# Attention scores and row maxima regrouped so that one head fills a PSUM bank, with the probability buffer, its waits and the PE issue order changed to match

A Trainium2 kernel in raw Bass, reviewed for correctness before it was run.

## The reference

~~~python
import numpy as np
import jax
import jax.numpy as jnp
def _softmax(x, axis=-1):
    return jax.nn.softmax(x, axis=axis)
def _gelu(x):
    return jax.nn.gelu(x, approximate=True)
def _silu(x):
    return jax.nn.silu(x)
def _sigmoid(x):
    return jax.nn.sigmoid(x)
def _layernorm(x, axis=-1, eps=1e-05):
    m = jnp.mean(x, axis=axis, keepdims=True)
    v = jnp.var(x, axis=axis, keepdims=True)
    return (x - m) / jnp.sqrt(v + eps)
def _scatter_add(tgt, idx, src, axis=0):
    return tgt.at[idx].add(src)
def _segment_sum(src, seg, n):
    return jax.ops.segment_sum(src, seg, n)
kernel_name = 'mk_seq_postln_d1_jaxref_r8_c1433a'
def setup_inputs(seed: int=0):
    np.random.seed(seed)
    _w = jnp.asarray
    def _L0_attn_setup():
        import jax, jax.numpy as jnp
        import numpy as np
        B, S, D_IN = (2, 256, 128)
        H, D_HID = (16, 128)
        HD = D_HID // H
        key = jax.random.key(seed)
        ks = jax.random.split(key, 9)
        s_in = 1.0 / np.sqrt(D_IN)
        s_hid = 1.0 / np.sqrt(D_HID * H)
        return {'x': jax.random.normal(ks[0], (B, S, D_IN), dtype=jnp.float32), 'Wq': jax.random.uniform(ks[1], (D_IN, D_HID), jnp.float32, -s_in, s_in), 'bq': jax.random.uniform(ks[2], (D_HID,), jnp.float32, -s_in, s_in), 'Wk': jax.random.uniform(ks[3], (D_IN, D_HID), jnp.float32, -s_in, s_in), 'bk': jax.random.uniform(ks[4], (D_HID,), jnp.float32, -s_in, s_in), 'Wv': jax.random.uniform(ks[5], (D_IN, D_HID), jnp.float32, -s_in, s_in), 'bv': jax.random.uniform(ks[6], (D_HID,), jnp.float32, -s_in, s_in), 'Wo': jax.random.uniform(ks[7], (D_HID, D_HID), jnp.float32, -s_hid, s_hid), 'bo': jax.random.uniform(ks[8], (D_HID,), jnp.float32, -s_hid, s_hid)}
    _L0_attn_in = _L0_attn_setup()
    def _L0_ffn_setup():
        import jax, jax.numpy as jnp
        import numpy as np
        D_MODEL = 128
        H_SHARED = 256
        H_ROUTED = 128
        N_EXPERTS = 8
        TOP_K = 2
        key = jax.random.key(seed)
        ks = jax.random.split(key, 8)
        B, T = (2, 256)
        sc_d = 1.0 / np.sqrt(D_MODEL)
        sc_hs = 1.0 / np.sqrt(H_SHARED)
        sc_hr = 1.0 / np.sqrt(H_ROUTED)
        return {'x': jax.random.normal(ks[0], (B, T, D_MODEL), dtype=jnp.float32), 'router_w': jax.random.normal(ks[1], (N_EXPERTS, D_MODEL), dtype=jnp.float32) * sc_d, 'router_bias': jnp.zeros((N_EXPERTS,), dtype=jnp.float32), 'sw1': jax.random.normal(ks[2], (D_MODEL, H_SHARED), dtype=jnp.float32) * sc_d, 'sw3': jax.random.normal(ks[3], (D_MODEL, H_SHARED), dtype=jnp.float32) * sc_d, 'sw2': jax.random.normal(ks[4], (H_SHARED, D_MODEL), dtype=jnp.float32) * sc_hs, 'ew1': jax.random.normal(ks[5], (N_EXPERTS, D_MODEL, H_ROUTED), dtype=jnp.float32) * sc_d, 'ew2': jax.random.normal(ks[6], (N_EXPERTS, H_ROUTED, D_MODEL), dtype=jnp.float32) * sc_hr}
    _L0_ffn_in = _L0_ffn_setup()
    _d = {'L0_attn_x': _L0_attn_in['x'], 'L0_attn_Wq': _L0_attn_in['Wq'], 'L0_attn_bq': _L0_attn_in['bq'], 'L0_attn_Wk': _L0_attn_in['Wk'], 'L0_attn_bk': _L0_attn_in['bk'], 'L0_attn_Wv': _L0_attn_in['Wv'], 'L0_attn_bv': _L0_attn_in['bv'], 'L0_attn_Wo': _L0_attn_in['Wo'], 'L0_attn_bo': _L0_attn_in['bo'], 'L0_ffn_router_w': _L0_ffn_in['router_w'], 'L0_ffn_router_bias': _L0_ffn_in['router_bias'], 'L0_ffn_sw1': _L0_ffn_in['sw1'], 'L0_ffn_sw3': _L0_ffn_in['sw3'], 'L0_ffn_sw2': _L0_ffn_in['sw2'], 'L0_ffn_ew1': _L0_ffn_in['ew1'], 'L0_ffn_ew2': _L0_ffn_in['ew2']}
    _x0 = _d['L0_attn_x']
    _d['L0_attn_x'] = jax.random.normal(jax.random.fold_in(jax.random.key(seed), 1), (8, 256, 128), dtype=_x0.dtype)
    del _x0
    return _d
def reference(L0_attn_x, L0_attn_Wq, L0_attn_bq, L0_attn_Wk, L0_attn_bk, L0_attn_Wv, L0_attn_bv, L0_attn_Wo, L0_attn_bo, L0_ffn_router_w, L0_ffn_router_bias, L0_ffn_sw1, L0_ffn_sw3, L0_ffn_sw2, L0_ffn_ew1, L0_ffn_ew2):
    def _L0_attn_ref(x, Wq, bq, Wk, bk, Wv, bv, Wo, bo):
        import jax, jax.numpy as jnp
        import numpy as np
        B, S, D_IN = (2, 256, 128)
        H, D_HID = (16, 128)
        HD = D_HID // H
        b, s, _ = x.shape
        def proj(W, bias):
            return (x @ W + bias).reshape(b, s, H, HD).transpose(0, 2, 1, 3)
        Q, K, V = (proj(Wq, bq), proj(Wk, bk), proj(Wv, bv))
        scale = 1.0 / np.sqrt(HD).astype(np.float32)
        scores = jnp.einsum('bhqd,bhkd->bhqk', Q, K) * scale
        attn = jax.nn.softmax(scores, axis=-1)
        attended = jnp.einsum('bhqk,bhkd->bhqd', attn, V)
        attended = attended.transpose(0, 2, 1, 3).reshape(b, s, D_HID)
        return attended @ Wo + bo
    def _L0_ffn_ref(x, router_w, router_bias, sw1, sw3, sw2, ew1, ew2):
        import jax, jax.numpy as jnp
        import numpy as np
        D_MODEL = 128
        H_SHARED = 256
        H_ROUTED = 128
        N_EXPERTS = 8
        TOP_K = 2
        B, T, C = x.shape
        xf = x.reshape(-1, C)
        shared_out = jax.nn.silu(xf @ sw1) * (xf @ sw3) @ sw2
        s = jax.nn.sigmoid((xf @ router_w.T).astype(jnp.float32))
        sel_scores = s + router_bias.astype(jnp.float32)
        _, topk_idx = jax.lax.top_k(sel_scores, TOP_K)
        s_sel = jnp.take_along_axis(s, topk_idx, axis=1)
        denom = s_sel.sum(axis=1, keepdims=True)
        gates = jnp.where(denom > 1e-09, s_sel / (denom + 1e-09), 1.0 / TOP_K).astype(x.dtype)
        one_hot = jax.nn.one_hot(topk_idx, N_EXPERTS, dtype=x.dtype)
        comb = jnp.einsum('nke,nk->ne', one_hot, gates)
        h = jax.nn.gelu(jnp.einsum('nd,edh->neh', xf, ew1), approximate=False)
        y = jnp.einsum('neh,ehd->ned', h, ew2)
        routed_out = jnp.einsum('ned,ne->nd', y, comb)
        return (shared_out + routed_out).reshape(B, T, C)
    x = L0_attn_x
    x = _layernorm(x + _L0_attn_ref(x, L0_attn_Wq, L0_attn_bq, L0_attn_Wk, L0_attn_bk, L0_attn_Wv, L0_attn_bv, L0_attn_Wo, L0_attn_bo), axis=-1)
    x = _layernorm(x + _L0_ffn_ref(x, L0_ffn_router_w, L0_ffn_router_bias, L0_ffn_sw1, L0_ffn_sw3, L0_ffn_sw2, L0_ffn_ew1, L0_ffn_ew2), axis=-1)
    return x
_drawn_inputs = setup_inputs
def setup_inputs(seed=0):
    import zlib
    import numpy as np
    out = dict(_drawn_inputs(seed))
    spreads = {'L0_ffn_router_bias': (0.0, 0.1)}
    factors = {'L0_attn_Wq': 3.826, 'L0_attn_bq': 8.0, 'L0_attn_Wk': 4.031, 'L0_attn_bk': 8.0}
    for name, (base, spread) in spreads.items():
        noise = np.random.default_rng([zlib.crc32(name.encode()), seed]).standard_normal(out[name].shape)
        drawn = base * np.exp(spread * noise) if base else spread * noise
        out[name] = jnp.asarray(drawn.astype(out[name].dtype))
    for name, factor in factors.items():
        out[name] = (out[name] * factor).astype(out[name].dtype)
    return out
~~~

## The kernel before

This version failed with a data race:

~~~text
PsumBankConflict: PSUM bank conflict (core 0): PE WRITE(max_bank0) and the earlier PE WRITE(max_bank0) both use PSUM bank 2, partitions 0-31, and nothing orders them: the earlier instruction is PE instruction #5 and engine PE is only synchronized with PE instructions through #2. PSUM collision: two Tensor Engine matmuls from different row tiles (stationary operands at SBUF partitions 32 and 0, tiling mode 32x128) write the same PSUM bank quadrant (partitions 0-127 and 0-127) without ordering. The PE array runs different row tiles of one tiling mode concurrently; on trn2 this is NRT error 1004 (PSUM_COLLISION) at 4 or more fp32 columns per matmul and silently wrong sums at 1-2 columns. Order the two with a semaphore wait, or put them on different banks. (neuron-cc's scheduler fences such pairs, in a pass concourse does not run; Tile serializes the accesses to each PSUM bank.)
Prior Instruction I-1971 :  PE Matmult wait:S[first_done]>=2 out=[dt.float32@max_bank0_set+256:[[512, 128], [1, 256]]] in=[dt.float32r@kstack_set+262144:[[8192, 24], [1, 256]], dt.float32r@qstack_set+262144:[[8192, 24], [1, 128]]] start_tensor_calc=True stop_tensor_calc=True tile_size=(32, 128) tile_position=(32, 0) 
[cut]
~~~

Parts that the change does not touch are left out, as marked.

~~~python
from contextlib import ExitStack
import numpy as np
import concourse.bass as bass
from concourse import mybir
F32 = mybir.dt.float32
F32R = mybir.dt.float32r
ALU = mybir.AluOpType
ACT = mybir.ActivationFunctionType
AX = mybir.AxisListType
P = 128
NB, S = 8, 256
H, HD = 16, 8
TOK = NB * S
NTILE = TOK // P
GT = 512
NG = TOK // GT
TPG = GT // P
QT = S // P
NT = 4
HPS = 4
NHALF = NB * NT * QT
NMAX = 3
NE = 8
PIECES = 16
NSH = 2
NU = NSH + NE
NHB = 4
VW = HD + 1
GR = 3 * HD
KROWS = GR + 2
UNITS = [(0, S), (S, S)] + [(g * GT, GT) for g in range(1, NG)]
COPIES = ((1, 0, 0, 0), (0, 0, 1, None))
SCALE = float(np.float32(1.0) / np.sqrt(np.float32(HD)))
EPS = 1e-5
SPLIT = 512 + NE * P
W1, W3, E1, W2, E2, RW = 0, 256, 512, 512 + NE * P, 512 + NE * P + 256, 512 + 2 * NE * P + 256
WCOLS = RW + NE
# ... lines 38 to 40 left out
def lay_out_slots():
# ... lines 42 to 53 left out
    for s in range(NHALF):
        for n, u in enumerate(clumps.get(s, ())):
            slot = Slot(None, m if m < NHALF else None)
            m += 1
            if done < s:
# ... lines 59 to 63 left out
            slots.append(slot)
        slot = at[s] = Slot(s, m if m < NHALF else None)
        m += 1
        while done < s - 1:
# ... lines 68 to 134 left out
    for slot in slots:
        slot.jobs += [("rstd2", n) for kind, n in slot.jobs if kind == "finT"]
    return slots
FIN = [(g, 0, TPG) for g in range(NG - 1)] + [(NG - 1, t, t + TPG // 2) for t in (0, TPG // 2)]
def build_layer(nc, x, x_t, w_attn, w_first, b_first, b_rows, w_ffn, out):
    ctx = ExitStack()
    with ctx:
        def sb(name, shape, dt=F32):
            return ctx.enter_context(nc.sbuf_tensor(name, shape, dt))
        def sem(name):
            return ctx.enter_context(nc.semaphore(name))
        gate_dram = nc.dram_tensor("gate_scratch", (NG, NE, GT), F32, kind="Internal").ap()
        stack_dram = [nc.dram_tensor(f"stack_scratch{i}", (HPS, 4, HD, NT, TOK), F32, kind="Internal").ap() for i in range(2)]
# ... lines 148 to 153 left out
        rw = sb("rw", [P, NE])
        wf_hi = sb("wf_hi", [P, SPLIT], F32R)
        wf_lo = sb("wf_lo", [P, SPLIT], F32R)
        rw_parts = sb("rw_parts", [P, 2, NE], F32R)
        ident = sb("ident", [P, P])
        earlier = sb("earlier", [P, NE, NE])
        minus_half = sb("minus_half", [P, TPG])
        first_cols = sb("first_cols", [P, 2 * NT + 2])
        b1, lo_rows = first_cols[:, 0:2 * NT], first_cols[:, 2 * NT:]
        xs = sb("xs", [P, NTILE, P])
        yt_hi = sb("yt_hi", [P, TOK], F32R)
        yt_lo = sb("yt_lo", [P, TOK], F32R)
        xt = sb("xt", [P, 2, GT])
        qstack = sb("qstack", [P, NT, TOK], F32R)
        kstack = sb("kstack", [P, NT, TOK], F32R)
        stacks = (qstack, kstack)
        gates_mem = sb("gates_mem", [P, 2, NE * GT])
        qk = gates_mem[:, 0, 0:2 * GT].rearrange("p (i t) -> p i t", i=2)
        ones = gates_mem[:, 0, 2 * GT:3 * GT]
        parts = [gates_mem[:, 1, n * 4 * GT:(n + 1) * 4 * GT].rearrange("p (i h t) -> p i h t", i=2, h=2).bitcast(F32R)
                 for n in range(2)]
        v = sb("v", [P, NTILE * H // 2, 3 * VW])
        v_parts = v[:, :, :].rearrange("p n (k w) -> p n k w", k=3)
        top = sb("top", [P, HPS, NT, QT])
        top_parts = sb("top_parts", [P, 2, HPS, 2, NT, QT], F32R)
        top_rows = sb("top_rows", [2 * NT * HPS, 2, S], F32R)
        probs_mem = sb("probs_mem", [P, 4 * HPS * S])
        probs = probs_mem[:, :].rearrange("p (n j) -> p n j", n=4)
        w1 = probs_mem[:, 0:2 * NT * P].rearrange("p (t i d) -> p t i d", t=NT, i=2)
        first_lo = probs_mem[:, 2 * NT * P:2 * NT * P + 4 * S].rearrange("p (n i t) -> p n i t", n=2, i=2)
        first_hi = probs_mem[:, 2 * NT * P + 4 * S:2 * NT * P + 6 * S].rearrange("p (i t) -> p i t", i=2).bitcast(F32R)
        att_raw = sb("att_raw", [P, 2, 2, S])
        rsum = sb("rsum", [P, QT * H // 2, 2])
        att = sb("att", [P, QT, P])
        att_t = sb("att_t", [P, S])
        res1 = sb("res1", [P, QT, P])
        stats1 = sb("stats1", [P, QT, 6])
        mv1 = sb("mv1", [P, QT, 2])
        rstd1 = sb("rstd1", [P, QT])
        expl = sb("expl", [P, TPG, NE])
        sig = sb("sig", [P, TPG, NE])
        sel = sb("sel", [P, TPG, NE])
        diff = sb("diff", [P, TPG, NE, NE])
        tie = sb("tie", [P, TPG, NE, NE])
        rank = sb("rank", [P, TPG, NE])
        mask = sb("mask", [P, TPG, NE])
        picked = sb("picked", [P, TPG, NE])
        den = sb("den", [P, TPG])
        den_ok = sb("den_ok", [P, TPG])
        den_inv = sb("den_inv", [P, TPG])
        equal_share = sb("equal_share", [P, TPG])
        comb = sb("comb", [P, TPG, NE])
        comb_t = sb("comb_t", [NE, 2, S])
        act_out = sb("act_out", [P, 2, GT])
# ... lines 208 to 213 left out
        ring = [ctx.enter_context(nc.psum_tensor(f"ring{i}", [P, 512], F32)) for i in range(2)]
        max_bank = [ctx.enter_context(nc.psum_tensor(f"max_bank{i}", [P, 512], F32)) for i in range(NMAX)]
        pv_bank = ctx.enter_context(nc.psum_tensor("pv_bank", [P, 512], F32))
        misc_bank = ctx.enter_context(nc.psum_tensor("misc_bank", [P, 512], F32))
        sum_bank = ctx.enter_context(nc.psum_tensor("sum_bank", [P, 512], F32))
        first_bank = [ring[0], ring[1], pv_bank, ring[0]]
        acc_bank = [sum_bank, sum_bank, max_bank[0], sum_bank]
        xt_loaded = [sem(f"xt_loaded{u}") for u in range(len(UNITS))]
        x_loaded, wa_loaded, brow_loaded, rw_loaded, wf_loaded = (
# ... lines 223 to 232 left out
        max_scores, max_taken, top_split = sem("max_scores"), sem("max_taken"), sem("top_split")
        scores_made, probs_made, pv_made, pv_taken = sem("scores_made"), sem("probs_made"), sem("pv_made"), sem("pv_taken")
        misc_made, misc_act, misc_dve = sem("misc_made"), sem("misc_act"), sem("misc_dve")
        dve_chain, pool_chain = sem("dve_chain"), sem("pool_chain")
# ... lines 237 to 245 left out
        slots = lay_out_slots()
        last_max = max(n for n, slot in enumerate(slots) if slot.m is not None)
        first_sum = min(n for n, slot in enumerate(slots) if ("down", 0) in slot.jobs)
        TAKER = {"k": "act", "q": "act", "v": "act", "bo": "dve", "shift": "act", "norm": "dve", "attT": "act", "wo": "dve",
                 "yT": "dve", "router": "act", "combT": "act", "third": "hid", "finT": "dve"}
        def taker(u):
            return "dve" if u in (("k", 1), ("q", 1)) else TAKER[u[0]]
        uses, bank_of, before = [], {}, {}
        latest = {}
        for n, slot in enumerate(slots):
            banks = [misc_bank, sum_bank] if n < first_sum else [misc_bank] if n <= last_max else [misc_bank] + max_bank[1:]
            for kind, u in slot.jobs:
                use = ("third", u) if kind == "unit" and u % NU < NSH else (kind, u)
                if use[0] not in TAKER:
                    continue
                bank = banks[len(uses) % len(banks)]
                before[use], bank_of[use], latest[bank.name] = latest.get(bank.name), bank, use
                uses.append(use)
                if bank is sum_bank:
                    last_in_sum = use
        made = {u: i + 1 for i, u in enumerate(uses)}
        taken = {u: sum(taker(w) == taker(u) for w in uses[:i + 1]) for i, u in enumerate(uses)}
        staged = [u for u in uses if u[0] in ("q", "k")]
        ring_uses = []
        for slot in slots:
            if slot.s is not None:
                ring_uses += [("scores", 2 * slot.s), ("scores", 2 * slot.s + 1)]
            ring_uses += [job for job in slot.jobs if job[0] == "unit"]
        ring_at = {use: n for n, use in enumerate(ring_uses)}
        def ring_of(use):
            return ring[ring_at[use] % 2]
        def misc_of(u):
            return bank_of[u]
        def hid_count(u):
            return u + 1
        def wait_taken(eng, u):
            if taker(u) == "hid":
                eng.wait_ge(hid_made, hid_count(u[1]))
            else:
                eng.wait_ge({"act": misc_act, "dve": misc_dve}[taker(u)], taken[u])
        def wait_bank(eng, u):
            if before[u] is not None:
                wait_taken(eng, before[u])
            elif made[u] - 1 and bank_of[u] in max_bank:
                eng.wait_ge(max_taken, 2 * NHALF)
        def wait_fetched(eng, u):
            eng.wait_ge(stack_loaded[u], 32)
        def wait_stored(eng, u):
            for i in range(2):
                eng.wait_ge(stack_stored[u][i], 16 * 4)
        def unit_of(b):
            return b if b < 2 else 1 + b // 2
        def link(eng, chain, count, ins):
            count[0] += 1
            ins.then_inc(chain, 1)
            eng.wait_ge(chain, count[0])
        def tokens(g):
            return slice(g * GT, (g + 1) * GT)
        def tiles(g):
            return slice(g * TPG, (g + 1) * TPG)
        block = ctx.enter_context(nc.Block())
        @block.sync
        def _(sp):
# ... lines 309 to 319 left out
            for slot in slots:
                for kind, n in slot.jobs:
# ... lines 322 to 326 left out
                    if kind == "store":
                        u, i = n
                        (t0, size), k = UNITS[u], staged.index(("qk"[i], u))
                        for c, part in enumerate(COPIES[i]):
                            if part is None:
                                sp.wait_ge(ones_set, 1)
                                src = ones[:, 0:size]
                            else:
                                src = parts[(u - 1) % 2][:, i, part, 0:size].bitcast(F32)
                                if not part:
                                    sp.wait_ge(qk_hi_made, k + 1)
                                elif u == 1:
                                    wait_taken(sp, ("qk"[i], u))
                                else:
                                    sp.wait_ge(qk_lo_made, k - 1)
                            dst = stack_dram[i][:, c, :, :, t0:t0 + size].rearrange("j d t s -> j (d t) s")
# ... lines 343 to 349 left out
                    if kind == "shift":
                        wait_taken(sp, (kind, n))
                        for j in range(HPS):
                            sp.dma_start(qstack[32 * j + GR:32 * j + KROWS, :, n * S:(n + 1) * S].bitcast(F32),
                                         top_rows[8 * j:8 * j + 8, n % 2, :].bitcast(F32)).then_inc(shift_loaded[n % 2], 16)
                    if kind == "load w":
# ... lines 356 to 360 left out
                    if kind == "load gates":
                        if n == 0:
                            sp.wait_ge(qk_lo_made, len(staged) - 2)
                        if n < 2:
                            for u in range(1, len(UNITS)):
                                wait_stored(sp, u)
                        else:
                            sp.wait_ge(hid_made, hid_count((n - 2) * NU + NU - 1))
                        for i in range(2):
# ... lines 370 to 457 left out
                        pool.wait_ge(route_dve, 3 * n + 2)
                        chain(pool.tensor_scalar(mask[:, :, :], rank[:, :, :], 1.5, None, ALU.is_lt))
                        pool.tensor_tensor(picked[:, :, :], mask[:, :, :], sig[:, :, :], ALU.mult).then_inc(route_pool, 1)
                    if kind == "route5":
                        pool.wait_ge(route_dve, 3 * n + 3)
                        chain(pool.tensor_scalar(den_ok[:, :], den[:, :], 1e-9, None, ALU.is_gt))
                        chain(pool.tensor_scalar(equal_share[:, :], den_ok[:, :], -0.5, 0.5, ALU.mult, ALU.add))
                        chain(pool.tensor_tensor(den_inv[:, :], den_inv[:, :], den_ok[:, :], ALU.mult))
                        chain(pool.tensor_tensor(picked[:, :, :], picked[:, :, :],
                                                 den_inv[:, :, None].to_broadcast([P, TPG, NE]), ALU.mult))
                        chain(pool.tensor_tensor(mask[:, :, :], mask[:, :, :],
                                                 equal_share[:, :, None].to_broadcast([P, TPG, NE]), ALU.mult))
                        if n:
                            pool.wait_ge(misc_made, made["combT", 2 * n - 1])
                        pool.tensor_tensor(comb[:, :, :], picked[:, :, :], mask[:, :, :], ALU.add).then_inc(route_pool, 1)
        @block.scalar
        def _(act):
            cols = w_first.rearrange("p (t i d) -> p t i d", t=NT, i=2)
            act.dma_start(w1[:, 0, :, :], cols[:, 0, :, :]).then_inc(w1_loaded[0], 16)
            act.dma_start(first_cols[:, :], b_first).then_inc(first_cols_loaded, 16)
            act.dma_start(w1[:, 1:, :, :], cols[:, 1:, :, :]).then_inc(w1_loaded[1], 16)
            act.dma_start(wa_all[:, :], w_attn).then_inc(wa_loaded, 16)
            act.dma_start(rw[:, :], w_ffn[:, RW:]).then_inc(rw_loaded, 16)
            for slot in slots:
                s = slot.s
                if s is not None:
                    if s >= 4:
                        act.wait_ge(pv_made, s - 3)
                    for r in range(2):
                        act.wait_ge(scores_made, 2 * s + r + 1)
                        nc.scalar.activation(probs[:, s % 4, r * 512:(r + 1) * 512], ring_of(("scores", 2 * s + r))[:, :],
                                             ACT.Exp, scale=SCALE).then_inc(probs_made, 1)
                for p in slot.pv:
                    if p % 4 == 3:
                        act.wait_ge(pv_made, p + 1)
                        n = p // 4
                        if n >= 4:
                            act.wait_ge(misc_made, made["norm", n // 2 - 2])
                        nc.scalar.copy(att_raw[:, n // 2 % 2, n % 2, :], pv_bank[:, 0:S]).then_inc(pv_taken, 1)
                for kind, b in slot.jobs:
                    if TAKER.get(kind) == "act" or kind == "yT":
                        act.wait_ge(misc_made, made[kind, b])
                    if kind in TAKER:
                        misc = misc_of((kind, b))
                    if kind == "first":
                        bank = first_bank[b]
                        act.wait_ge(first_proj, b + 1)
                        if b == 0:
                            act.wait_ge(first_cols_loaded, 16)
                        if b:
                            act.wait_ge(first_lo_made, 2 * b)
                        for i in range(2):
                            nc.scalar.activation(first_hi[:, i, :], bank[:, i * S:(i + 1) * S], ACT.Identity,
                                                 bias=b1[:, i * NT + b:i * NT + b + 1]).then_inc(first_hi_made, 1)
                        act.wait_ge(first_hi_made, 2 * b + 2)
                        if b >= 2:
                            act.wait_ge(first_done, 2 * (b - 1))
                        for i in range(2):
                            nc.scalar.activation(first_lo[:, b % 2, i, :], first_hi[:, i, :].bitcast(F32), ACT.Identity,
                                                 scale=lo_rows[:, i:i + 1]).then_inc(first_lo_made, 1)
                    if kind in ("q", "k"):
                        i, n = "qk".index(kind), UNITS[b][1]
                        if staged.index((kind, b)) == 0:
                            act.wait_ge(wa_loaded, 16)
                        if b >= 3:
                            wait_stored(act, b - 2)
                        nc.scalar.activation(parts[(b - 1) % 2][:, i, 0, 0:n], misc[:, 0:n], ACT.Identity,
                                             bias=bqkv[:, i:i + 1]).then_inc(qk_hi_made, 1)
                        if b >= 3:
                            act.wait_ge(qk_lo_made, staged.index((kind, b - 1)) - 1)
                        if b >= 2:
                            nc.scalar.activation(qk[:, i, :], misc[:, :], ACT.Identity, bias=bqkv[:, i:i + 1]).then_inc(misc_act, 1)
# ... lines 530 to 533 left out
                    if kind == "shift":
                        if b >= 2:
                            act.wait_ge(shift_loaded[b % 2], 16 * HPS * (b // 2))
                        nc.scalar.copy(top_rows[:, b % 2, :], misc[0:2 * NT * HPS, 0:S]).then_inc(misc_act, 1)
                    if kind == "attT":
                        nc.scalar.copy(att_t[:, :], misc[:, 0:S]).then_inc(misc_act, 1)
                    if kind == "yT":
                        nc.scalar.copy(yt_hi[:, b * S:(b + 1) * S], misc[:, 0:S]).then_inc(yt_hi_made, 1)
                    if kind == "router":
                        if b % 2 == 0 and b:
                            act.wait_ge(route_dve, 3 * (b // 2) - 2)
                        nc.scalar.activation(expl[:, QT * (b % 2):QT * (b % 2) + QT, :],
                                             misc[:, 0:QT * NE].rearrange("p (t e) -> p t e", e=NE), ACT.Exp,
                                             scale=-1.0).then_inc(misc_act, 1)
                    if kind == "combT":
                        if b >= 2:
                            act.wait_ge(gate_stored[b % 2], 16 * (b // 2))
                        nc.scalar.copy(comb_t[:, b % 2, :], misc[0:NE, 0:S]).then_inc(misc_act, 1)
                    if kind == "unit":
                        act.wait_ge(up_made, b + 1)
                        if b >= 2:
                            act.wait_ge(hid_made, hid_count(b - 2))
                        bank = ring_of((kind, b))
                        if b % NU < NSH:
                            nc.scalar.activation(act_out[:, b % 2, :], bank[:, :], ACT.Tanh, scale=0.5).then_inc(act_made, 1)
                        else:
                            nc.scalar.activation(act_out[:, b % 2, :], bank[:, :], ACT.Gelu).then_inc(act_made, 1)
                    if kind == "accT":
                        g, t0, t1 = FIN[b]
                        if t0 == 0:
                            act.wait_ge(down_made, NU * (g + 1))
                            if g:
                                act.wait_ge(misc_made, made["finT", g - 1])
                        c = slice(t0 * P, t1 * P)
                        nc.scalar.copy(acc_t[:, c], acc_bank[g][:, c]).then_inc(acc_taken, 1)
        @block.vector
        def _(dve):
            cnt = [0]
            def chain(ins):
                link(dve, dve_chain, cnt, ins)
            for slot in slots:
                if slot.m is not None:
                    m = slot.m
                    (b, t), qt = divmod(m // 2, NT), m % 2
                    if b and m % 8 == 0:
                        dve.wait_ge(top_split, b)
                    for r in range(2):
                        dve.wait_ge(max_scores, 2 * m + r + 1)
                        dve.tensor_reduce(top[:, 2 * r:2 * r + 2, t, qt],
                                          max_bank[(2 * m + r) % NMAX][:, :].rearrange("p (h k) -> p h k", h=2),
                                          AX.X, ALU.max).then_inc(max_taken, 1)
                    if m % 8 == 7:
                        dve.wait_ge(max_taken, 2 * m + 2)
                        if b >= 2:
                            dve.wait_ge(misc_made, made["shift", b - 2])
                        tops = top[:, :, :, :].rearrange("p j t q -> p j (t q)")
                        hi, lo = (top_parts[:, b % 2, :, n, :, :].rearrange("p j t q -> p j (t q)") for n in range(2))
                        chain(dve.tensor_scalar(hi, tops, -1.0, None, ALU.mult))
                        dve.scalar_tensor_tensor(out=lo, in0=tops, scalar=-1.0, in1=hi.bitcast(F32), op0=ALU.mult,
                                                 op1=ALU.subtract).then_inc(top_split, 1)
                for kind, b in slot.jobs:
                    if kind in TAKER:
                        misc = misc_of((kind, b))
                    if kind == "first":
                        for i in range(2):
                            dve.wait_ge(first_lo_made, 2 * b + i + 1)
                            dve.scalar_tensor_tensor(out=stacks[i][:, b, 0:S], in0=first_bank[b][:, i * S:(i + 1) * S],
                                                     scalar=b1[:, i * NT + b:i * NT + b + 1], in1=first_lo[:, b % 2, i, :],
                                                     op0=ALU.add, op1=ALU.subtract).then_inc(first_done, 1)
                    if kind in ("q", "k") and b == 1:
                        i, n = "qk".index(kind), UNITS[b][1]
                        dve.wait_ge(qk_hi_made, staged.index((kind, b)) + 1)
                        dve.scalar_tensor_tensor(out=parts[0][:, i, 1, 0:n], in0=misc[:, 0:n], scalar=bqkv[:, i:i + 1],
                                                 in1=parts[0][:, i, 0, 0:n].bitcast(F32), op0=ALU.add,
                                                 op1=ALU.subtract).then_inc(misc_dve, 1)
# ... lines 609 to 685 left out
                    if kind == "unit":
                        g, n = divmod(b, NU)
                        dve.wait_ge(act_made, b + 1)
                        if b >= NHB:
                            dve.wait_ge(down_made, b - NHB + 1)
                        if n < NSH:
                            dve.scalar_tensor_tensor(out=act_out[:, b % 2, :], in0=act_out[:, b % 2, :], scalar=1.0,
                                                     in1=ring_of((kind, b))[:, :], op0=ALU.add, op1=ALU.mult).then_inc(sh_read, 1)
                            dve.wait_ge(sh_read, NSH * g + n + 1)
                            dve.scalar_tensor_tensor(out=hid[:, b % NHB, :], in0=act_out[:, b % 2, :], scalar=0.5,
                                                     in1=misc_of(("third", b))[:, :], op0=ALU.mult, op1=ALU.mult).then_inc(hid_made, 1)
                        else:
                            dve.wait_ge(gates_loaded[g % 2], 16 * (g // 2 + 1))
                            e = n - NSH
# ... lines 700 to 713 left out
                            ins = dve.bn_aggr(mv2[:, t, :], stats2[:, t, :])
                        ins.then_inc(fin_stats, 1)
                    if kind == "norm2":
                        g, t0, t1 = FIN[b]
                        dve.wait_ge(fin_rstd, b + 1)
                        for t in range(t0, t1):
                            ins = dve.tensor_scalar(xs[:, g * TPG + t, :], res2[:, t, :], mv2[:, t, 0:1],
                                                    rstd2[:, t:t + 1], ALU.subtract, ALU.mult)
                        ins.then_inc(fin_out, 1)
        @block.tensor
        def _(pe):
            mm = nc.tensor.matmul
            def three(out_ap, w_hi, w_lo, m_hi, m_lo, first, last):
                mm(out_ap, w_lo, m_hi, start=first, stop=False)
                mm(out_ap, w_hi, m_lo, start=False, stop=False)
                return mm(out_ap, w_hi, m_hi, start=False, stop=last)
            def wait_ring(use):
                if ring_at[use] < 2:
                    return
                kind, n = ring_uses[ring_at[use] - 2]
                if kind == "scores":
                    pe.wait_ge(probs_made, n + 1)
                elif n % NU < NSH:
                    pe.wait_ge(sh_read, NSH * (n // NU) + n % NU + 1)
                else:
                    pe.wait_ge(act_made, n + 1)
            def scores(s, j):
                (b, t), kt = divmod(s // 2, NT), s % 2
                rows, k = slice(32 * j, 32 * j + KROWS), b * S + kt * P
                ins = mm(ring_of(("scores", 2 * s + j // 2))[:, j % 2 * S:(j % 2 + 1) * S], kstack[rows, t, k:k + P],
                         qstack[rows, t, b * S:(b + 1) * S], start=True, stop=True)
                if j % 2:
                    ins.then_inc(scores_made, 1)
            def maxima(m, j):
                (b, t), qt = divmod(m // 2, NT), m % 2
                rows, q = slice(32 * j, 32 * j + GR), b * S + qt * P
                ins = mm(max_bank[(2 * m + j // 2) % NMAX][:, j % 2 * S:(j % 2 + 1) * S], qstack[rows, t, q:q + P],
                         kstack[rows, t, b * S:(b + 1) * S], start=True, stop=True)
                if j % 2 == 0:
                    ins.then_inc(max_scores, 1)
            def times_v(p):
                (b, t), kt = divmod(p // 2, NT), p % 2
                n, k = divmod(t, 2)
                if p == 0:
                    pe.wait_ge(v_ones_set, 2)
                if t == 0 and kt == 0 and b in (0, 1, 2, 4, 6):
                    wait_taken(pe, ("v", unit_of(b)))
                if p % 4 == 0 and p:
                    pe.wait_ge(pv_taken, p // 4)
                pe.wait_ge(probs_made, 2 * p + 2)
                for j in range(HPS):
                    ins = mm(pv_bank[32 * j:32 * j + 2 * VW, 0:S],
                             v[:, (QT * b + kt) * H // 2 + HPS * n + j, k * VW:(k + 2) * VW],
                             probs[:, p % 4, j * S:(j + 1) * S], start=p % 4 == 0, stop=p % 4 == 3)
                ins.then_inc(pv_made, 1)
            pe.wait_ge(ident_set, 1)
            for slot in slots:
                s, m = slot.s, slot.m
                if s is not None:
                    if s == 0:
                        pe.wait_ge(first_done, 2 * NT)
                    if s % 8 == 0:
                        pe.wait_ge(shift_loaded[s // 8 % 2], 16 * HPS * (s // 16 + 1))
                    for r in range(2):
                        wait_ring(("scores", 2 * s + r))
                if m is not None:
                    if m < 8 and m % 2 == 0:
                        pe.wait_ge(first_done, m + 2)
                    if m % 8 == 0 and m:
                        wait_fetched(pe, unit_of(m // 8))
                    if m:
                        pe.wait_ge(max_taken, 2 * m - 1)
                for js, jm in ((0, 1), (2, 3), (1, 0), (3, 2)):
                    if s is not None:
                        scores(s, js)
                    if m is not None:
                        maxima(m, jm)
                for p in slot.pv:
                    times_v(p)
                for kind, b in slot.jobs:
                    if kind in TAKER:
                        misc = misc_of((kind, b))
                        wait_bank(pe, (kind, b))
                    if kind == "first":
                        if b == 0:
                            pe.wait_ge(xt_loaded[0], 16)
                        if b < 2:
                            pe.wait_ge(w1_loaded[b], 16)
                        if b == 3:
                            pe.wait_ge(first_done, 2)
                        for i in range(2):
                            ins = mm(first_bank[b][:, i * S:(i + 1) * S], w1[:, b, i, :], xt[:, 0, 0:S], start=True, stop=True)
                        ins.then_inc(first_proj, 1)
                    if kind in ("q", "k"):
                        t0, n = UNITS[b]
                        if (kind, b) == staged[0]:
                            pe.wait_ge(wa_loaded, 16)
                        pe.wait_ge(xt_loaded[b], 16)
                        mm(misc[:, 0:n], wa[:, "qk".index(kind), :], xt[:, t0 // GT % 2, t0 % GT:t0 % GT + n],
                           start=True, stop=True).then_inc(misc_made, 1)
                    if kind == "v":
                        t0, n = UNITS[b]
                        for t in range(n // P):
                            c = t0 % GT + t * P
                            ins = mm(misc[:, t * P:(t + 1) * P], xt[:, t0 // GT % 2, c:c + P], wa[:, 2, :], start=True, stop=True)
                        ins.then_inc(misc_made, 1)
                    if kind == "bo":
                        mm(misc[:, 0:P], bqkv[:, 2:3].to_broadcast([P, P]), wa[:, 3, :], start=True, stop=True).then_inc(misc_made, 1)
                    if kind == "shift":
                        pe.wait_ge(top_split, b + 1)
                        for t in range(QT):
                            ins = nc.tensor.transpose(
                                misc[0:2 * NT * HPS, t * P:(t + 1) * P],
                                top_parts[:, b % 2, :, :, :, t].rearrange("p j n t -> p (j n t)").bitcast(F32), ident[:, :])
                        ins.then_inc(misc_made, 1)
# ... lines 829 to 840 left out
                    if kind == "wo":
                        wait_taken(pe, ("attT", b))
                        for t in range(QT):
                            ins = mm(misc[:, t * P:(t + 1) * P], att_t[:, t * P:(t + 1) * P], wa[:, 3, :],
                                     start=True, stop=True)
                        ins.then_inc(misc_made, 1)
# ... lines 847 to 859 left out
                    if kind == "combT":
                        if b < 4:
                            pe.wait_ge(route_pool, 4 * (b // 2) + 4)
                        else:
                            pe.wait_ge(route_dve, 3 * (b // 2) + 3)
                        for t in range(QT):
                            ins = nc.tensor.transpose(misc[0:NE, t * P:(t + 1) * P], comb[:, QT * (b % 2) + t, :], ident[:, :])
                        ins.then_inc(misc_made, 1)
                    if kind == "unit":
                        g, n = divmod(b, NU)
                        if b == 0:
                            pe.wait_ge(w_split, PIECES)
                        wait_taken(pe, ("yT", 2 * g + 1))
                        wait_ring((kind, b))
                        bank = ring_of((kind, b))
                        if n < NSH:
                            c = slice(W1 + n * P, W1 + (n + 1) * P)
# ... lines 877 to 879 left out
                            three(misc_of(("third", b))[:, :], wf_hi[:, c], wf_lo[:, c], yt_hi[:, tokens(g)],
                                  yt_lo[:, tokens(g)], True, True).then_inc(up_made, 1)
                        else:
                            c = slice(E1 + (n - NSH) * P, E1 + (n - NSH + 1) * P)
                            three(bank[:, :], wf_hi[:, c], wf_lo[:, c], yt_hi[:, tokens(g)], yt_lo[:, tokens(g)],
                                  True, True).then_inc(up_made, 1)
                    if kind == "down":
                        g, n = divmod(b, NU)
                        if n == 0:
                            if g == 0:
                                wait_taken(pe, last_in_sum)
                            elif g == 2:
                                pe.wait_ge(max_taken, 2 * NHALF)
                            else:
                                pe.wait_ge(acc_taken, 1 if g == 1 else 2)
                        pe.wait_ge(hid_made, hid_count(b))
                        c = W2 + n * P
                        mm(acc_bank[g][:, :], wf[:, c:c + P], hid[:, b % NHB, :], start=n == 0,
                           stop=n == NU - 1).then_inc(down_made, 1)
                    if kind == "finT":
# ... lines 900 to 904 left out
_ARGS = ("x", "x_t", "w_attn", "w_first", "b_first", "b_rows", "w_ffn")
def lay_out(i):
    def by_group_d_tile(w):
        return w.reshape(-1, 2, HPS, 2, HD).transpose(0, 2, 4, 1, 3).reshape(w.shape)
    def stacked(w):
        heads = w.reshape(-1, 2, HPS, 2, HD).transpose(0, 1, 3, 2, 4).reshape(-1, NT, HPS, 1, HD)
        rows = np.zeros((len(w), NT, HPS, 32), w.dtype)
        rows[..., 0:GR] = np.broadcast_to(heads, (len(w), NT, HPS, 3, HD)).reshape(len(w), NT, HPS, GR)
        return rows.reshape(len(w), NT, P)
    xs = np.asarray(i["L0_attn_x"])
    wq, wk = (by_group_d_tile(np.asarray(i[f"L0_attn_W{n}"])) for n in "qk")
# ... lines 916 to 919 left out
    row = np.arange(P)[:, None] % 32
    b_first[:, NT:] += (row >= GR) & (row < KROWS)
    low = np.concatenate([row < HD, (row >= 2 * HD) & (row < GR)], axis=1)
    b_first = np.concatenate([b_first, low.astype(b_first.dtype)], axis=1)
    b_rows = np.concatenate([np.asarray(i["L0_attn_bo"]), np.asarray(i["L0_ffn_router_bias"])])[None]
    rows = lambda w: np.asarray(w).transpose(1, 0, 2).reshape(P, -1)
    w_ffn = np.concatenate([np.asarray(i["L0_ffn_sw1"]), np.asarray(i["L0_ffn_sw3"]), rows(i["L0_ffn_ew1"]),
                            rows(np.asarray(i["L0_ffn_sw2"]).reshape(NSH, P, P)), rows(i["L0_ffn_ew2"]),
                            np.asarray(i["L0_ffn_router_w"]).T], axis=1)
    return dict(zip(_ARGS, (xs, xs.reshape(TOK, P).T, w_attn, w_first, b_first, b_rows, w_ffn)))
def kernel(**inputs):
    import concourse.bacc as _bacc
# ... lines 932 to 934 left out
    args = [nc.dram_tensor(n, a.shape, mybir.dt.from_np(a.dtype), kind="ExternalInput").ap() for n, a in arrays.items()]
    args.append(nc.dram_tensor("out_dram", (NB, S, P), F32, kind="ExternalOutput").ap())
    build_layer(nc, *args)
    return _run(nc, [arrays], core_ids=[0]).results[0]["out_dram"]
~~~

## The change

Each PSUM bank of scores or maxima now holds one head with both of its 128-row tiles, so every matmul that fills a bank comes from the same 32-row tile of the PE array. A half step `s` covers two heads and both key tiles, and a half step `m` covers two heads and both query tiles. `s_heads` and `m_heads` are phased oppositely so that scores and maxima issued side by side use different row groups. The probabilities become two buffers, each holding one (batch, head tile) pair, and the waits around them are restated per pair.

~~~diff
--- before.py
+++ after.py
@@ -176,10 +176,10 @@
         v_parts = v[:, :, :].rearrange("p n (k w) -> p n k w", k=3)
         top = sb("top", [P, HPS, NT, QT])
         top_parts = sb("top_parts", [P, 2, HPS, 2, NT, QT], F32R)
         top_rows = sb("top_rows", [2 * NT * HPS, 2, S], F32R)
-        probs_mem = sb("probs_mem", [P, 4 * HPS * S])
-        probs = probs_mem[:, :].rearrange("p (n j) -> p n j", n=4)
+        probs_mem = sb("probs_mem", [P, 2 * HPS * QT * S])
+        probs = probs_mem[:, :].rearrange("p (n j q) -> p n j q", n=2, j=HPS)
         w1 = probs_mem[:, 0:2 * NT * P].rearrange("p (t i d) -> p t i d", t=NT, i=2)
         first_lo = probs_mem[:, 2 * NT * P:2 * NT * P + 4 * S].rearrange("p (n i t) -> p n i t", n=2, i=2)
         first_hi = probs_mem[:, 2 * NT * P + 4 * S:2 * NT * P + 6 * S].rearrange("p (i t) -> p i t", i=2).bitcast(F32R)
         att_raw = sb("att_raw", [P, 2, 2, S])
@@ -271,8 +271,12 @@
             if slot.s is not None:
                 ring_uses += [("scores", 2 * slot.s), ("scores", 2 * slot.s + 1)]
             ring_uses += [job for job in slot.jobs if job[0] == "unit"]
         ring_at = {use: n for n, use in enumerate(ring_uses)}
+        def s_heads(s):
+            return (0, 1) if s % 2 == 0 else (2, 3)
+        def m_heads(m):
+            return (2, 3) if m % 2 == 0 else (0, 1)
         def ring_of(use):
             return ring[ring_at[use] % 2]
         def misc_of(u):
             return bank_of[u]
@@ -480,13 +484,14 @@
             act.dma_start(rw[:, :], w_ffn[:, RW:]).then_inc(rw_loaded, 16)
             for slot in slots:
                 s = slot.s
                 if s is not None:
-                    if s >= 4:
-                        act.wait_ge(pv_made, s - 3)
+                    i = s // 2
+                    if i >= 2:
+                        act.wait_ge(pv_made, 2 * (i - 1))
                     for r in range(2):
                         act.wait_ge(scores_made, 2 * s + r + 1)
-                        nc.scalar.activation(probs[:, s % 4, r * 512:(r + 1) * 512], ring_of(("scores", 2 * s + r))[:, :],
+                        nc.scalar.activation(probs[:, i % 2, s_heads(s)[r], :], ring_of(("scores", 2 * s + r))[:, :],
                                              ACT.Exp, scale=SCALE).then_inc(probs_made, 1)
                 for p in slot.pv:
                     if p % 4 == 3:
                         act.wait_ge(pv_made, p + 1)
@@ -573,14 +578,14 @@
                 link(dve, dve_chain, cnt, ins)
             for slot in slots:
                 if slot.m is not None:
                     m = slot.m
-                    (b, t), qt = divmod(m // 2, NT), m % 2
+                    b, t = divmod(m // 2, NT)
                     if b and m % 8 == 0:
                         dve.wait_ge(top_split, b)
                     for r in range(2):
                         dve.wait_ge(max_scores, 2 * m + r + 1)
-                        dve.tensor_reduce(top[:, 2 * r:2 * r + 2, t, qt],
+                        dve.tensor_reduce(top[:, m_heads(m)[r], t, :],
                                           max_bank[(2 * m + r) % NMAX][:, :].rearrange("p (h k) -> p h k", h=2),
                                           AX.X, ALU.max).then_inc(max_taken, 1)
                     if m % 8 == 7:
                         dve.wait_ge(max_taken, 2 * m + 2)
@@ -736,21 +741,21 @@
                 elif n % NU < NSH:
                     pe.wait_ge(sh_read, NSH * (n // NU) + n % NU + 1)
                 else:
                     pe.wait_ge(act_made, n + 1)
-            def scores(s, j):
-                (b, t), kt = divmod(s // 2, NT), s % 2
+            def scores(s, r, kt):
+                (b, t), j = divmod(s // 2, NT), s_heads(s)[r]
                 rows, k = slice(32 * j, 32 * j + KROWS), b * S + kt * P
-                ins = mm(ring_of(("scores", 2 * s + j // 2))[:, j % 2 * S:(j % 2 + 1) * S], kstack[rows, t, k:k + P],
+                ins = mm(ring_of(("scores", 2 * s + r))[:, kt * S:(kt + 1) * S], kstack[rows, t, k:k + P],
                          qstack[rows, t, b * S:(b + 1) * S], start=True, stop=True)
-                if j % 2:
+                if kt == QT - 1:
                     ins.then_inc(scores_made, 1)
-            def maxima(m, j):
-                (b, t), qt = divmod(m // 2, NT), m % 2
+            def maxima(m, r, qt):
+                (b, t), j = divmod(m // 2, NT), m_heads(m)[r]
                 rows, q = slice(32 * j, 32 * j + GR), b * S + qt * P
-                ins = mm(max_bank[(2 * m + j // 2) % NMAX][:, j % 2 * S:(j % 2 + 1) * S], qstack[rows, t, q:q + P],
+                ins = mm(max_bank[(2 * m + r) % NMAX][:, qt * S:(qt + 1) * S], qstack[rows, t, q:q + P],
                          kstack[rows, t, b * S:(b + 1) * S], start=True, stop=True)
-                if j % 2 == 0:
+                if qt == QT - 1:
                     ins.then_inc(max_scores, 1)
             def times_v(p):
                 (b, t), kt = divmod(p // 2, NT), p % 2
                 n, k = divmod(t, 2)
@@ -759,13 +764,13 @@
                 if t == 0 and kt == 0 and b in (0, 1, 2, 4, 6):
                     wait_taken(pe, ("v", unit_of(b)))
                 if p % 4 == 0 and p:
                     pe.wait_ge(pv_taken, p // 4)
-                pe.wait_ge(probs_made, 2 * p + 2)
+                pe.wait_ge(probs_made, 4 * (p // 2 + 1))
                 for j in range(HPS):
                     ins = mm(pv_bank[32 * j:32 * j + 2 * VW, 0:S],
                              v[:, (QT * b + kt) * H // 2 + HPS * n + j, k * VW:(k + 2) * VW],
-                             probs[:, p % 4, j * S:(j + 1) * S], start=p % 4 == 0, stop=p % 4 == 3)
+                             probs[:, p // 2 % 2, j, kt * S:(kt + 1) * S], start=p % 4 == 0, stop=p % 4 == 3)
                 ins.then_inc(pv_made, 1)
             pe.wait_ge(ident_set, 1)
             for slot in slots:
                 s, m = slot.s, slot.m
@@ -782,13 +787,14 @@
                     if m % 8 == 0 and m:
                         wait_fetched(pe, unit_of(m // 8))
                     if m:
                         pe.wait_ge(max_taken, 2 * m - 1)
-                for js, jm in ((0, 1), (2, 3), (1, 0), (3, 2)):
-                    if s is not None:
-                        scores(s, js)
-                    if m is not None:
-                        maxima(m, jm)
+                for t in range(QT):
+                    for r in range(2):
+                        if s is not None:
+                            scores(s, r, t)
+                        if m is not None:
+                            maxima(m, r, t)
                 for p in slot.pv:
                     times_v(p)
                 for kind, b in slot.jobs:
                     if kind in TAKER:
~~~

## The check

The check is the build for the chip, then a run in the instruction-level simulator with its race detector on. The run must end, and the outputs must be finite and agree with the reference within bounds. The ways it can end:

A. it passes
B. a data race: two accesses to the same memory (SBUF, PSUM or DRAM) that nothing orders, a PSUM bank conflict among them
C. a semaphore race: a wait that different increments can meet, or an increment or clear that is not ordered with a wait and can change what the wait sees
D. deadlock or hang: instructions wait on each other for ever, whether the build finds the cycle, the simulator stops, or the run times out
E. NaN or inf turns up in an output or on the way
F. wrong values: finite, but they differ from the reference by more than the check allows
G. a read of memory that was never written or still holds another tile's data, or an access out of bounds
H. the build refuses the kernel: no space, an operand or instruction that the hardware rules do not allow, or a check of the builder such as low-precision accumulation
I. the chip stops the program with an error

## The review, before the run

**Row-tile collision in a bank.** `maxima(m, r, qt)` writes `max_bank[(2 * m + r) % NMAX]` with the single head `m_heads(m)[r]` for both `qt`. `scores(s, r, kt)` does the same on the ring. Each fill therefore has one row tile, and the reported pair (rows 32 and 0 in `max_bank0`) is gone. The PSUM page of the Trainium skill says that different row tiles writing one bank quadrant collide, while different banks do not. The eight matmuls of a slot go to four distinct banks.

**Reuse of the max banks.** Tiles 2m and 2m+1 replace tiles 2m-3 and 2m-2. `pe.wait_ge(max_taken, 2 * m - 1)` covers tiles through 2m-2. DVE took that tile after `max_scores` 2m-1, which is incremented by the `r=0, qt=1` matmul of m-1. The matmul with `qt=0` into that bank is earlier in PE order. Safe.

**Reuse of the ring.** `wait_ring` waits for `probs_made >= n + 1`. Exp n itself waits for `scores_made`, incremented at `kt == QT - 1`. The order r=0 then r=1 at the last tile matches `2 * s + r + 1`. Units in the ring keep their old waits. Safe.

**Counts.** There are still two `scores_made`, two `max_scores`, two `probs_made` and two `max_taken` per half step, and one `pv_made` per p.

**Probability buffer.** Pair i uses `i % 2`. Before writing, ACT waits for `pv_made >= 2 * (i - 1)`, so p = 2i-4 and 2i-3, the readers of pair i-2, are complete. PE waits for `4 * (p // 2 + 1)`, which is all four heads of the pair. Total size is unchanged at 4096 columns. The aliases `w1`, `first_lo` and `first_hi` are finished before the first exp, because PE waits for `first_done, 2 * NT` before `scores(0)`.

**Layout.** Probability columns are `kt*S + q`, and `times_v` reads `j, kt * S:(kt + 1) * S`. `top[:, j, t, :]` receives `[P, 2]` from a `[P, 2, 256]` reduction, with qt as the bank half. The shift path reads `top` in an unchanged shape. The m values of one batch cover all heads, tiles and query tiles. `m % 8 == 7` still closes a batch.

**Deadlock in ordinary slots.** Slot s runs p up to s-2 (`while done < s - 1`). For even p that needs exps through s-1, all issued earlier. ACT at s = 2i needs p = s-3, which PE issues no later than slot s-1. No cycle.

**Least trusted place: the filler slots.** Before slot s, `if done < s:` allows p up to s-1. An even p now needs the scores of p+1 as well. With s odd and p = s-1, PE would wait for `probs_made >= 2s+2` before issuing `scores(s)`, and would hang.

Entering a clump before s with `done = s-2`, the first filler takes s-2 and the second takes s-1. A clump of two or more before an odd s is therefore fatal. Before an even s it is harmless, because the wait is 2s and those exps are already issued. Single-unit clumps are harmless too when `done` enters at s-2.

The clump positions are not shown, so this is not closed by a visible line. Batch and group boundaries are multiples of 8 and 16, which makes even positions more likely. The chosen head phase pays off only when m and s keep equal parity, which suggests that the schedule was consulted.

**Residual.** The earlier failure stopped at about the seventh PE matmul, so later code gets no evidence from that run. No operand shape changes in a way the builder should refuse. Arithmetic per score and per maximum is the same.

Chances: A 0.51, B 0.09, C 0.02, D 0.24, E 0.02, F 0.07, G 0.02, H 0.02, I 0.01.

Forecast: A

## The result

The version deadlocked.

~~~text
DeadlockException: Deadlock detected!
simulate(): machine quiescent with 38 timeline(s) still parked — deadlock:
  core 0 I-1495: parked on SemWait { wait: SyncWait { sync_type: semaphore, id: 155, ant_name: Some("yt_hi_made"), wait_mode: sem_ge_imm, wait_value: Some(4), wait_reg: None }, receive_overhead_ns: 7 }
  core 0 I-1497: parked on DeviceAcquire { device: Engine { engine: DVE, component: WAIT_STAGE }, role: OTHER, parts: DeviceParts { mask: 65535, mode: 0 } }
  core 0 I-1499: parked on DeviceAcquire { device: Engine { engine: DVE, component: WAIT_STAGE }, role: OTHER, parts: DeviceParts { mask: 65535, mode: 0 } }
  core 0 I-1501: parked on DeviceAcquire { device: Engine { engine: DVE, component: WAIT_STAGE }, role: OTHER, parts: DeviceParts { mask: 65535, mode: 0 } }
  core 0 I-1503: parked on DeviceAcquire { device: Engine { engine: DVE, component: WAIT_STAGE }, role: OTHER, parts: DeviceParts { mask: 65535, mode: 0 } }
  core 0 I-1505: parked on DeviceAcquire { device: Engine { engine: DVE, component: WAIT_STAGE }, role: OTHER, parts: DeviceParts { mask: 65535, mode: 0 } }
  core 0 I-1507: parked on DeviceAcquire { device: Engine { engine: DVE, component: WAIT_STAGE }, role: OTHER, parts: DeviceParts { mask: 65535, mode: 0 } }
  core 0 I-1509: parked on DeviceAcquire { device: Engine { engine: DVE, component: WAIT_STAGE }, role: OTHER, parts: DeviceParts { mask: 65535, mode: 0 } }
  core 0 I-1511: parked on DeviceAcquire { device: Engine { engine: DVE, component: WAIT_STAGE }, role: OTHER, parts: DeviceParts { mask: 65535, mode: 0 } }
  core 0 I-1519: parked on DeviceAcquire { device: Engine { engine: DVE, component: ISSUE_QUEUE }, role: OTHER, parts: DeviceParts { mask: 65535, mode: 0 } }
  core 0 I-193: parked on SemWait { wait: SyncWait { sync_type: semaphore, id: 148, ant_name: Some("misc_act"), wait_mode: sem_ge_imm, wait_value: Some(29), wait_reg: None }, receive_overhead_ns: 0 }
  core 0 I-2899: parked on DeviceAcquire { device: Engine { engine: PE, component: WAIT_STAGE }, role: OTHER, parts: DeviceParts { mask: 65535, mode: 0 } }
  core 0 I-2899: parked on SemWait { wait: SyncWait { sync_type: semaphore, id: 149, ant_name: Some("misc_dve"), wait_mode: sem_ge_imm, wait_value: Some(15), wait_reg: None }, receive_overhead_ns: 29 }
  core 0 I-2900: parked on DeviceAcquire { device: Engine { engine: PE, component: WAIT_STAGE }, role: OTHER, parts: DeviceParts { mask: 65535, mode: 0 } }
  core 0 I-2901: parked on DeviceAcquire { device: Engine { engine: PE, component: WAI
~~~

## The repair

A later version passed the same check. Against the failing version:

~~~diff
--- before.py
+++ after.py
@@ -257,19 +257,19 @@
             for kind, u in slot.jobs:
                 use = ("third", u) if kind == "unit" and u % NU < NSH else (kind, u)
                 if use[0] not in TAKER:
                     continue
                 bank = banks[len(uses) % len(banks)]
                 before[use], bank_of[use], latest[bank.name] = latest.get(bank.name), bank, use
                 uses.append(use)
                 if bank is sum_bank:
                     last_in_sum = use
-        made = {u: i + 1 for i, u in enumerate(uses)}
+        made = {u: sum(w[0] != "third" for w in uses[:i + 1]) for i, u in enumerate(uses)}
         taken = {u: sum(taker(w) == taker(u) for w in uses[:i + 1]) for i, u in enumerate(uses)}
         staged = [u for u in uses if u[0] in ("q", "k")]
         ring_uses = []
         for slot in slots:
             if slot.s is not None:
                 ring_uses += [("scores", 2 * slot.s), ("scores", 2 * slot.s + 1)]
             ring_uses += [job for job in slot.jobs if job[0] == "unit"]
         ring_at = {use: n for n, use in enumerate(ring_uses)}
         def s_heads(s):
@@ -284,19 +284,19 @@
             return u + 1
         def wait_taken(eng, u):
             if taker(u) == "hid":
                 eng.wait_ge(hid_made, hid_count(u[1]))
             else:
                 eng.wait_ge({"act": misc_act, "dve": misc_dve}[taker(u)], taken[u])
         def wait_bank(eng, u):
             if before[u] is not None:
                 wait_taken(eng, before[u])
-            elif made[u] - 1 and bank_of[u] in max_bank:
+            elif bank_of[u] in max_bank:
                 eng.wait_ge(max_taken, 2 * NHALF)
         def wait_fetched(eng, u):
             eng.wait_ge(stack_loaded[u], 32)
         def wait_stored(eng, u):
             for i in range(2):
                 eng.wait_ge(stack_stored[u][i], 16 * 4)
         def unit_of(b):
             return b if b < 2 else 1 + b // 2
         def link(eng, chain, count, ins):
~~~

## Which parts matter

Each of these was run through the same check:

- only the part of the repair at lines 266 to 266 (from `made = {u: i + 1 for i, u in enumerate(uses)}`) of the failing version: passed the check
- only the part of the repair at lines 293 to 293 (from `elif made[u] - 1 and bank_of[u] in max_bank:`) of the failing version: deadlocked, as before

## Why

The fault is in the numbering of `misc_made`, in a line that the change did not touch:

`made = {u: i + 1 for i, u in enumerate(uses)}`

`uses` lists every use of a miscellaneous PSUM bank, and `("third", u)` is among them (`use = ("third", u) if kind == "unit" and u % NU < NSH else (kind, u)`). A third use does take a bank. Its closing matmul, however, signals a different semaphore:

`three(misc_of(("third", b))[:, :], ...).then_inc(up_made, 1)`

The other PE jobs shown that write a misc bank end with an increment of `misc_made`. Each third that precedes a use therefore raises `made` for that use by one without any increment to match.

With `NSH` 2 and `NG` 4 there are eight thirds, two per group. Waits before the first third are exact. Waits for uses after both thirds of group 0 are at least two too high, and the last use in the list is numbered `len(uses)` while only `len(uses)` - 8 increments exist.

A wait that is k too high is met only if the PE can make k more counted uses first. The PE cannot run far ahead, because `wait_bank` makes it wait until the previous use of the same bank is taken. There are two banks before `first_sum` and then only `misc_bank` until `last_max`.

The message fits a cycle around batch 3:
- I-1495, with the DVE queue behind it, waits for `yt_hi_made` 4. In the code shown only ACT's `yT` copy increments that semaphore, once per batch, so the fourth copy is missing.
- That copy stands in ACT's code after `act.wait_ge(misc_made, made[kind, b])`, which is two too high for `yT` 3 if both thirds of group 0 precede it.
- I-2899 on the PE waits for `misc_dve` 15. The uses that DVE takes are two staged ones (`k` 1 and `q` 1), `bo`, and `norm`, `wo` and `yT` per batch. That is 2 + 1 + 3 × 4 = 15 at `yT` 3, if no `finT` and no later batch comes earlier.
- On that reading the increments that ACT still needs come after I-2899 in PE order, so the PE waits for DVE, DVE for ACT, and ACT for the PE.

The repair's line `made = {u: sum(w[0] != "third" for w in uses[:i + 1]) ...}` counts only uses that increment `misc_made`. It passed the check alone. It cures the fault, since each wait then equals the number of increments through its own use.

The other line drops `made[u] - 1` from `wait_bank`. Alone it deadlocked as before. A bank from `max_bank` is handed out only after `last_max`, when many uses have been counted, so the dropped test was already true wherever it mattered.

The regrouping of scores and maxima did not cause the deadlock. The version before holds the same `made` line, and its reported conflict was on PE instruction #5's bank, long before any third use. The repaired version keeps the regrouping and passes.

The evidence does not settle which ACT instruction was parked, because the list is cut off. It also does not settle which PE line issued the wait for 15 (`wait_bank`, `wait_taken(pe, ("yT", 2 * g + 1))`, `wait_taken(pe, last_in_sum)` or a line left out), nor what I-193's wait for `misc_act` 29 belongs to. The slot order is left out.

## On a chip

It would hang on a chip too, because the engines would wait on semaphore values that the PE cannot supply until those same waits are met. This rests on the code and on the Trainium skill's page Debugging Trainium Hangs, which names an unsatisfiable set of semaphore waits as a cause of kernel hangs. No chip run is shown.

## The review in hindsight

The forecast was A. The review put 0.24 on D, but for another cause: filler slots in which `times_v` might wait for scores not yet issued. The version with only the `made` line repaired keeps those waits and that schedule and passes, so that hang does not occur.

The gap is in the paragraph on counts, which is right in what it states: "There are still two `scores_made`, two `max_scores`, two `probs_made` and two `max_taken` per half step, and one `pv_made` per p." It counted the semaphores that the change touches and left `misc_made` out, which assumed that the unchanged bookkeeping was sound.

The review itself noted that "later code gets no evidence from that run", since the earlier version stopped within the first PE matmuls. It did not then audit the `misc_made` waits in that later code.

Two visible places would have shown the fault. One is the `uses` loop, which appends `("third", u)` and is numbered by `i + 1`. The other is the PE's `unit` job, where the third's matmul carries `.then_inc(up_made, 1)`.

## What to carry to other kernels

When the version before failed early, the code after that point is unproven, so its semaphore counts need the same audit as the changed lines. Where wait values come from the position in a list, check for every kind of entry that it increments the very semaphore waited on. An entry that shares the bank but signals elsewhere makes every later wait numbered from that list too high, and with one or two banks the producer may be unable to run far enough ahead to cover the gap.
